# A change to a kernel

A Trainium2 kernel in raw Bass. Each change is traced through the code before it is run; then its result is given, and at the end why.

## The inputs

From the reference program:

~~~python
kernel_name = 'mk_recurrent_d1_jaxref_r8_7c90e2'
_drawn_inputs = setup_inputs
def setup_inputs(seed: int=0):
    np.random.seed(seed)
    _w = jnp.asarray
    def _L0_attn_setup():
        import jax, jax.numpy as jnp
        import numpy as np
        D_MODEL = 256
        NUM_HEADS = 16
        HEAD_DIM = D_MODEL // NUM_HEADS
        SCALE = HEAD_DIM ** (-0.5)
        ALPHA = 1.0
        key = jax.random.key(seed)
        ks = jax.random.split(key, 9)
        B, T = (2, 256)
        s = 0.02
        w = lambda k: jax.random.normal(k, (D_MODEL, D_MODEL), jnp.float32) * s
        b = lambda k: jax.random.normal(k, (D_MODEL,), jnp.float32) * s
        return {'x': jax.random.normal(ks[0], (B, T, D_MODEL), jnp.float32), 'q_w': w(ks[1]), 'q_b': b(ks[2]), 'k_w': w(ks[3]), 'k_b': b(ks[4]), 'v_w': w(ks[5]), 'v_b': b(ks[6]), 'o_w': w(ks[7]), 'o_b': b(ks[8])}
    _L0_attn_in = _L0_attn_setup()
    def _L0_ffn_setup():
        import jax, jax.numpy as jnp
        import numpy as np
        NUM_EXPERTS = 8
        HIDDEN = 256
        INTER = 256
        TOP_K = 2
        key = jax.random.key(seed)
        ks = jax.random.split(key, 7)
        hidden_states = jax.random.normal(ks[0], (4, 256, HIDDEN), dtype=jnp.float32)
        gate_w = jax.random.normal(ks[1], (HIDDEN, NUM_EXPERTS), dtype=jnp.float32) * 0.02
        fc1_w = jax.random.normal(ks[2], (NUM_EXPERTS, HIDDEN, INTER), dtype=jnp.float32) * 0.02
        fc1_b = jnp.zeros((NUM_EXPERTS, INTER), dtype=jnp.float32)
        fc2_w = jax.random.normal(ks[3], (NUM_EXPERTS, INTER, HIDDEN), dtype=jnp.float32) * 0.02
        fc2_b = jnp.zeros((NUM_EXPERTS, HIDDEN), dtype=jnp.float32)
        alpha = jax.random.normal(ks[4], (NUM_EXPERTS,), dtype=jnp.float32)
        return {'hidden_states': hidden_states, 'gate_w': gate_w, 'fc1_w': fc1_w, 'fc1_b': fc1_b, 'fc2_w': fc2_w, 'fc2_b': fc2_b, 'alpha': alpha}
    _L0_ffn_in = _L0_ffn_setup()
    _d = {'L0_attn_x': _L0_attn_in['x'], 'L0_attn_q_w': _L0_attn_in['q_w'], 'L0_attn_q_b': _L0_attn_in['q_b'], 'L0_attn_k_w': _L0_attn_in['k_w'], 'L0_attn_k_b': _L0_attn_in['k_b'], 'L0_attn_v_w': _L0_attn_in['v_w'], 'L0_attn_v_b': _L0_attn_in['v_b'], 'L0_attn_o_w': _L0_attn_in['o_w'], 'L0_attn_o_b': _L0_attn_in['o_b'], 'L0_ffn_gate_w': _L0_ffn_in['gate_w'], 'L0_ffn_fc1_w': _L0_ffn_in['fc1_w'], 'L0_ffn_fc1_b': _L0_ffn_in['fc1_b'], 'L0_ffn_fc2_w': _L0_ffn_in['fc2_w'], 'L0_ffn_fc2_b': _L0_ffn_in['fc2_b'], 'L0_ffn_alpha': _L0_ffn_in['alpha']}
    _x0 = _d['L0_attn_x']
    _d['L0_attn_x'] = jax.random.normal(jax.random.fold_in(jax.random.key(seed), 1), (4, 1024, 256), dtype=_x0.dtype)
    del _x0
    return _d
def setup_inputs(seed=0):
    import zlib
    import numpy as np
    out = dict(_drawn_inputs(seed))
    spreads = {'L0_ffn_fc1_b': (0.0, 0.8), 'L0_ffn_fc2_b': (0.0, 0.8)}
    factors = {'L0_attn_q_w': 8.0,
     'L0_attn_q_b': 8.0,
     'L0_attn_k_w': 8.0,
     'L0_attn_k_b': 8.0,
     'L0_attn_v_w': 8.0,
     'L0_attn_v_b': 8.0,
     'L0_attn_o_w': 8.0,
     'L0_attn_o_b': 8.0,
     'L0_ffn_gate_w': 8.0,
     'L0_ffn_fc1_w': 8.0,
     'L0_ffn_fc2_w': 8.0,
     'L0_ffn_alpha': 8.0}
    for name, (base, spread) in spreads.items():
        noise = np.random.default_rng([zlib.crc32(name.encode()), seed]).standard_normal(out[name].shape)
        drawn = base * np.exp(spread * noise) if base else spread * noise
        out[name] = jnp.asarray(drawn.astype(out[name].dtype))
    for name, factor in factors.items():
        out[name] = (out[name] * factor).astype(out[name].dtype)
    return out
~~~

## The kernel

This version passes the check below. Parts that the changes do not touch are left out, as marked.

~~~python
import concourse.bass as bass
from concourse import mybir
from contextlib import ExitStack
fp32 = mybir.dt.float32
bf16 = mybir.dt.bfloat16
f32r = mybir.dt.float32r
i32 = mybir.dt.int32
ALU = mybir.AluOpType
ACT = mybir.ActivationFunctionType
AX = mybir.AxisListType
P = 128
B, T, D = 4, 1024, 256
# ... lines 13 to 15 left out
KT = D // P
# ... lines 17 to 25 left out
K_PART = (0, 0, 1)
# ... lines 27 to 31 left out
SCORE_ROWS = DATA_ROWS + DECAY_ROWS
ALL_ROWS = SCORE_ROWS + NSPLIT
ROW_TILE = P // 2
SIDES_OF_ARRAY = 2
HP = HQ // SIDES_OF_ARRAY
assert ALL_ROWS <= ROW_TILE
HALF_P = P // 2
def pieces():
# ... lines 40 to 49 left out
    for groups, width in plan:
        for blocks in groups:
            for side in FIRST_SIDE:
                found.append((side, blocks, width))
    return found
FIRST_SIDE = (0, 1)
PIECES = pieces()
NP = len(PIECES)
def slices():
    whole = lambda jb, c: [[(jb, h, 0)] for h in range(HQ)]
    two = lambda jb, other, at_: [[(jb, h, 0), (other, h, at_)] for h in range(HQ)]
    shared = lambda jb: [[(jb, h, 0), (jb, h + SIDES_OF_ARRAY, BANK // 2)] for h in range(SIDES_OF_ARRAY)]
    plan = [(0, whole(0, 0)), (0, two(1, 3, 3 * P)), (0, shared(2))]
    plan += [(1, whole(jb, 1)) for jb in range(TB // 2 + 1)]
    plan += [(1, two(5, 7, 3 * P)), (1, shared(6))]
    return plan
GROUPS = slices()
NG = len(GROUPS)
HALVES = [(g, c, parts) for g, (c, units) in enumerate(GROUPS) for parts in units]
NU = len(HALVES)
END_OF = [sum(len(units) for _, units in GROUPS[:g + 1]) for g in range(NG)]
FIRST_OF_C = (0, [c for c, _ in GROUPS].index(1))
LAST_OF_C = (FIRST_OF_C[1] - 1, NG - 1)
NSLOT = 8
RING = 2 * NSLOT
def first_column(jb, c):
    return max(P * jb, c * BANK)
ITEMS_AFTER = (3, 1, 1, 1, 0, 0, 2, 2, 0, 1, 0, 2, 1, 1, 4, 0, 1, 0, 2, 1, 0, 2, 1, 0, 2, 1, 1, 1, 1, 2, 1, 0, 2, 0, 1, 1)
# ... lines 78 to 84 stand in the diff
BETWEEN_BATCHES = ((25, 27, 29), (NU + 5, NU + 6, NU + 8))
COUNTS_STEP = 22
MAXIMA_STEP = 26
PIECE_BANKS, SCORE_BANKS = 4, 3
LAST_BANKS = 6
OUT_BANK = 7
assert len(BATCH_AFTER) == len(ITEMS_BEFORE_BATCH) == NB and len(ITEMS_AFTER) == NU
SHARES_STEP = 27
COUNTS_AT = 20
ROUTE_FROM = 3
AHEAD = 14
AHEAD_OF_MAXIMA = 4
PACE = 2
STORE_BESIDE = 8
NLOAD = 2 * SIDES_OF_ARRAY * len(K_PART)
def stream(ahead, more=2):
# ... lines 101 to 103 left out
    return [item for item in items if item[1] <= more]
# ... lines 105 to 113 left out
LAST_ITEM = PRO + 1 + WIN * (NQ - 2) + len(stream(1, more=1))
# ... lines 115 to 128 left out
NORMALISE_BESIDE = {tile + n: (b, n) for b, tile in ((1, 12), (2, 31), (3, 50)) for n in range(A_PIECES)}
X_PAIRS_BESIDE = range(25, SLOTS, 3)
CT = BANK // P
CHUNKS = 2
assert CHUNKS * CT == TB
PLAIN = 1
HALF = CT // 2
TRANSPOSE_AT = (1, 2)
DECAYS_AT = (1, 4, 6)
assert len(DECAYS_AT) == AUG
WARMING = 16
AUG_AT = 16512
EXPERTS_AT = AUG_AT + 4 * 2 * AUG * HP * T
FIRST_BANK = (6, 3)
ZERO_TILES = E
KEY_WEIGHTS = ("wk", "kb")
# ... lines 145 to 151 stand in the diff
assert DEEP == PAIRS
AHEAD_OF_PRODUCT = 2
EARLY_FREE = 6
def skewed(stages, begin):
    for n in range(begin, SLOTS):
        for what, ahead in stages:
            if 0 <= n + ahead < SLOTS:
                what(n + ahead, (n + ahead) % STEP)
def first_item(q):
    return PRO + WIN * q + (q > 0)
def items_of(q):
    items = stream(1, more=NQ - 1 - q)
    return items[:COUNTS_AT] + [("counts", 0, 0)] + items[COUNTS_AT:] if q == 0 else items
def items_at(i, n):
    steps = 8 * CHUNKS * (B - PLAIN)
# ... lines 167 to 172 stand in the diff
    for m in range(AHEAD_OF_PRODUCT):
        ahead(m)
    for m in range(NT // 2):
        what(m)
        if m + AHEAD_OF_PRODUCT < NT // 2:
            ahead(m + AHEAD_OF_PRODUCT)
def attention_moe_kernel(nc, x, wqT, wkT, wvT, woT, qb, kb, vb, ob, gate, w1, b1, w2, b2, alpha,
                         ident_f, ident_b, mask_neg, mask_negT, before, k_rows, q_rows, numbers, empty_rows, out):
    x_t = x.rearrange("b (t p) d -> p (b t) d", p=P)
    out_t = out.rearrange("b (t p) d -> p (b t) d", p=P)
    ctx = ExitStack()
    with ctx:
        def sb(name, shape, dt=fp32):
            return ctx.enter_context(nc.sbuf_tensor(name, shape, dt))
        def sem(name):
            return ctx.enter_context(nc.semaphore(name))
# ... lines 189 to 219 left out
        key_rows = sb("key_rows", [P, 3 * HALF_P], bf16)
        query_rows = sb("query_rows", [P, 3 * HALF_P], bf16)
        key_mask = sb("key_mask", [P, HALF_P], bf16)
        query_mask = sb("query_mask", [P, HALF_P], bf16)
# ... lines 224 to 247 left out
        parts = [cut_parts()]
        last_parts = at[0]
        parts += [cut_parts()]
# ... lines 251 to 317 left out
        sums = sb("sums", [P, B, P])
        mxa = sb("mxa", [P, HQ, TB + TB // 2])
        msplit = sb("msplit", [P, NSPLIT * TB * HQ])
        mT = sb("mT", [NSPLIT * TB * HQ, P])
        veps = sb("veps", [P, CT])
        std = sb("std", [P, CT])
        rstd = sb("rstd", [P, CHUNKS, CT])
        shift = sb("shift", [P, CHUNKS, CT])
        ps = ctx.enter_context(nc.psum_tensor("ps", [P, 8 * BANK], fp32))
        def bank(n, k=1):
            return ps[:, n * BANK:(n + k) * BANK]
        def piece_bank(base, i):
            return bank((base + i) % PIECE_BANKS)
        def score_bank(q, i):
            return bank(i % LAST_BANKS) if is_last(q) else bank(PIECE_BANKS + i % SCORE_BANKS)
        def prob_slot(q, i):
# ... lines 334 to 347 stand in the diff
        passed = sem("passed")
        gap_ready = sem("gap_ready"); gexp_ready = sem("gexp_ready")
        picked = sem("picked"); counts_out = sem("counts_out"); shares_ready = sem("shares_ready")
        route_step = sem("route_step"); summed = sem("summed"); bases_ready = sem("bases_ready"); routed = sem("routed")
        zeros_set = sem("zeros_set"); pads_ready = sem("pads_ready"); xs_zero = sem("xs_zero")
        rows_ready = sem("rows_ready"); x_moved = sem("x_moved"); scattered = sem("scattered")
        row_taken = sem("row_taken")
        moe_w_in = sem("moe_w_in")
        ones_set = sem("ones_set"); vq_ready = sem("vq_ready")
        aug_in = [sem(f"aug_in{n}") for n in range(AUG)]
        piece_done = sem("piece_done"); piece_used = sem("piece_used")
        m_split = sem("m_split"); mT_ready = sem("mT_ready"); m_in = sem("m_in")
        s_done = sem("s_done"); exp_done = sem("exp_done")
        pv_done = sem("pv_done"); o_out = sem("o_out")
        o_stored = [sem(f"o_stored{c}") for c in range(2)]; sums_in = sem("sums_in"); inverse_ready = sem("inverse_ready")
        inverse_out = sem("inverse_out"); inverse_in = sem("inverse_in"); a_normed = sem("a_normed")
        xg_in = [sem(f"xg_in{n}") for n in range(CH)]
        t1_done = sem("t1_done"); xgT_out = sem("xgT_out"); l1_done = sem("l1_done"); h_out = sem("h_out")
        g_done = sem("g_done"); w1_ready = sem("w1_ready"); l2_done = sem("l2_done")
        y_out = sem("y_out"); y_stored = [sem(f"y_stored{n}") for n in range(STEP)]
        x_all_in = sem("x_all_in"); a_in = [sem(f"a_in{b}") for b in range(B)]
        ya_in = [sem(f"ya_in{n}") for n in range(DEEP_Y)]
# ... lines 370 to 376 stand in the diff
        at_num += NT
        is_ahead = num_sb[:, at_num:at_num + E * E].rearrange("p (e f) -> p e f", e=E)
        at_num += E * E
        tile_index = num_sb[:, at_num:at_num + SLOTS]
        at_num += SLOTS
        y_row_f = num_sb[:, at_num:at_num + 2 * NT]
        at_num += 2 * NT
        assert at_num == numbers.shape[1]
        def spread(ap, n):
            return bass.AP(ap.tensor, ap.offset, [list(x) for x in ap.ap] + [[0, n]])
        def over(ap, n):
            return bass.AP(ap.tensor, ap.offset, [list(ap.ap[0]), [0, n]] + [list(x) for x in ap.ap[1:]])
        def many_zeros(n):
            return bass.AP(zeros.tensor, zeros.offset, [list(zeros.ap[0]), [0, n], [1, D]])
        best, first, second, gap, gexp, where, norm, low = col
        block = ctx.enter_context(nc.Block())
        @block.sync
        def _(sp):
            for c in range(CHUNKS):
                sp.sem_inc(parts_out[c], 16 * 4)
                sp.sem_inc(xn_out[c], 16)
            def load_masks():
# ... lines 399 to 408 stand in the diff
            sp.dma_start(idf[:, :], ident_f).then_inc(ident_in, 16)
            loads = {"wk": (wk_sb[:, :, :], weights(wkT)), "wq": (wq_sb[:, :, :], weights(wqT)),
                     "qb": (qb_sb[:, :], qb), "kb": (kb_sb[:, :], kb), "vb": (vb_sb[:, :], vb),
                     "wv": (wvg_sb[:, :, 0:D], weights(wvT)), "gate": (wvg_sb[:, :, D:D + E], weights(gate)),
                     "before": (before_sb[:, :], before),
                     "num": (num_sb[:, :], numbers), "alpha": (alpha_sb[:, :], alpha),
                     "wo": (wo_sb[:, :, :], weights(woT)), "ob": (ob_sb[:, :], ob)}
            for name in KEY_WEIGHTS:
                sp.dma_start(*loads[name]).then_inc(key_in, 16)
            for name in WEIGHTS:
                sp.dma_start(*loads[name]).then_inc(weights_in, 16)
            sp.dma_start(xb[1], x_t[:, CT:CHUNKS * CT, :]).then_inc(x_second, 16)
            def store_normalised(i, b, c):
                sp.wait_ge(xn_ready, i + 1)
                sp.wait_ge(xn_half, 1)
                sp.dma_start(xn_t[:, bass.ds(TB * b + CT * c, CT), :], xnb[c]).then_inc(xn_out[c], 16)
            def chunk(b, c, more):
                i = CHUNKS * b + c
                if more == 0:
                    load_maxima(0, 0)
                for n, (side, m) in enumerate(SIDES):
# ... lines 430 to 447 stand in the diff
            def load_rows(q, n, g):
                part, side, of_array = g // (2 * SIDES_OF_ARRAY), g // SIDES_OF_ARRAY % 2, g % SIDES_OF_ARRAY
                aug, src, parts_ = ((k_aug, k_parts, K_PART), (q_aug, q_parts, Q_PART))[side]
                first = ROW_TILE * of_array + HD * part
                heads = src[parts_[part], bass.ts(q, QF), :].rearrange("(j r d) t -> r d j t", r=SIDES_OF_ARRAY, d=HD)
                sp.dma_start(aug[n][first:first + HD, :, :].bitcast(fp32), heads[of_array]).then_inc(aug_in[n], 16)
            def load_maxima(q, n):
                sp.wait_ge(mT_ready, q + 1)
                for s in range(NSPLIT):
                    for side in range(SIDES_OF_ARRAY):
                        row, count = ROW_TILE * side + SCORE_ROWS + s, HP * TB
                        dst = k_aug[n][row:row + 1, :, :].bitcast(fp32)
                        first = (SIDES_OF_ARRAY * s + side) * count
                        sp.dma_start(dst.rearrange("o h (t i) -> o (h t) i", t=TB), mT[first:first + count, :]
                                     ).then_inc(m_in, 16)
            def store_head(q, c, h):
# ... lines 464 to 480 left out
                sp.wait_ge(inverse_ready, hi)
                sp.dma_start(of_batches(inv_dram, lo, hi), sums[:, lo:hi, :]).then_inc(inverse_out, 16)
            def load_inverses(n, b, first, count):
                sp.wait_ge(inverse_out, 16 * n + 16)
                if b > 0:
                    sp.wait_ge(a_normed, b)
                per = P // HD
                for g in range(first, first + count):
                    row = inv_dram[KT * per * b + g:KT * per * b + g + 1, :]
                    sp.dma_start(inverse[HD * g:HD * (g + 1), :, :],
                                 bass.AP(row.tensor, row.offset, [[0, HD], [per * T, KT], [1, T]])
                                 ).then_inc(inverse_in, 16)
            def load_a(b):
                sp.dma_start(a_all[:, b, :, :], a_f[:, b, :, :]).then_inc(a_in[b], 16)
            for b in range(B):
# ... lines 496 to 506 stand in the diff
                        sp.wait_ge(s_done, NU * q + 1 + PACE * g // 2)
                        load_rows(q + 2, (n + 2) % AUG, g)
                    if g == STORE_BESIDE and q > 0:
                        store_half(q - 1, 1)
                store_half(q, 0)
                if q + 1 < NQ:
                    load_maxima(q + 1, (n + 1) % AUG)
            window(0, 0)
            per = E // ROUNDS
            for q in range(1, FIRST_TAIL):
                window(q, q % AUG)
                t, r = (q - 1) // AUG, (q - 1) % AUG
                if r < per:
                    e = per * t + r
                    for dst, src in ((w1_sb, w1), (w2_sb, w2)):
# ... lines 522 to 549 left out
            for n in range(CH, SLOTS):
# ... lines 551 to 569 left out
                if n in X_PAIRS_BESIDE:
                    if n == X_PAIRS_BESIDE[0]:
                        sp.wait_ge(s_done, NU * NQ + 1)
# ... lines 573 to 589 left out
        def _(pool):
            nc.gpsimd.memset(zeros, 0.0).then_inc(zeros_set, 1)
            for rows in (key_rows, query_rows):
                nc.gpsimd.memset(rows[:, :], 0.0).then_inc(masks_clear, 1)
            pool.wait_ge(masks_clear, 2)
            for side in range(SIDES_OF_ARRAY):
                row = slice(ROW_TILE * side, ROW_TILE * side + 1)
                nc.gpsimd.memset(key_rows[row, 0:HALF_P], 1.0).then_inc(masks_set, 1)
                nc.gpsimd.memset(query_rows[row, P:P + HALF_P], 1.0).then_inc(masks_set, 1)
                nc.gpsimd.memset(key_mask[row, :], NEG).then_inc(masks_set, 1)
                nc.gpsimd.memset(query_mask[row, :], NEG).then_inc(masks_set, 1)
            pool.wait_ge(masks_set, 4 * SIDES_OF_ARRAY)
# ... lines 602 to 607 left out
            pool.wait_ge(xn_half, 1)
            load_x_chunk(CHUNKS)
            pool.wait_ge(weights_in, 16 * len(WEIGHTS))
            for n, (w, two) in enumerate(((wvg_sb, wvg_two), (wq_sb, wq_two))):
                pool.wait_ge(weights_high, n + 2)
                nc.gpsimd.tensor_tensor(two[1], w[:, :, :], two[0].bitcast(fp32), ALU.subtract).then_inc(weights_low, 1)
            def load_decays(n):
                for side in range(SIDES_OF_ARRAY):
                    row = ROW_TILE * side + DATA_ROWS
# ... lines 617 to 643 left out
            pool.wait_ge(consts_in, 16 * NCONST)
# ... lines 645 to 658 left out
            def total(dst, src):
                n = src.shape[-1]
                while n > 2:
                    half = (n + 1) // 2
                    after(nc.gpsimd.tensor_tensor(src[:, :, 0:n - half], src[:, :, 0:n - half], src[:, :, half:n],
                                                  ALU.add))
                    n = half
# ... lines 666 to 691 left out
            def clear_pads(e, q):
# ... lines 693 to 696 left out
                pool.wait_ge(exp_done, NU * q + PADS_STEP + SCORE_BANKS + 1)
# ... lines 698 to 712 left out
            def scatter(q, k):
# ... lines 714 to 719 left out
                for s in range(count):
                    pool.wait_ge(exp_done, NU * q + BETWEEN_BATCHES[k][s] + SCORE_BANKS + 1)
# ... lines 722 to 750 left out
        def _(act):
# ... lines 752 to 755 left out
                act.wait_ge(var_ready, i + 1)
                nc.scalar.activation(std[:, :], veps[:, :], ACT.Sqrt).then_inc(std_ready, 1)
            def take_transposed(i, c, k):
                act.wait_ge(xpose_done, 2 * i + k + 3)
                nc.scalar.activation(xnT_high[c][:, k, :], bank(6), ACT.Copy).then_inc(xT_ready, 1)
            def normalise_first():
                act.wait_ge(rstd_ready, 1)
                act.wait_ge(xn_out[0], 16)
                for t in range(HALF):
                    ins = nc.scalar.activation(xnb[0][:, t, :], xb[0][:, t, :], ACT.Identity,
                                               bias=shift[:, 0, t:t + 1], scale=rstd[:, 0, t:t + 1])
                ins.then_inc(xn_ready, 1)
            def take_values(i, b, c, t):
                act.wait_ge(v_done, 4 * i + t + 1)
                nc.scalar.activation(v_all[:, bass.ts(b, HQ), CT * c + t, :],
                                     bank(7)[:, 0:D].rearrange("p (g f) -> p g f", f=QF), ACT.Copy)
# ... lines 772 to 778 stand in the diff
                                         bias=(kbs_sb, qb_sb)[side][:, m:m + 1]).then_inc(first_done, 1)
                    if n in TRANSPOSE_AT and more > 0:
                        take_transposed(i + 1, 1 - c, TRANSPOSE_AT.index(n))
                    take_values(i, b, c, n)
                    if n == 0 and more == 1:
                        act.wait_ge(rstd_ready, CHUNKS * B)
                        nc.scalar.activation(std[:, :], veps[:, :], ACT.Exp)
                    if n == 1 and more > 1:
                        roots(i + 2)
            roots(0)
            normalise_first()
            act.wait_ge(key_in, 16 * len(KEY_WEIGHTS))
            nc.scalar.activation(wk_two[0], wk_sb[:, :, :], ACT.Identity, scale=SCALE).then_inc(weights_high, 1)
            take_transposed(0, 0, 0)
            act.wait_ge(weights_in, 16 * len(WEIGHTS))
            nc.scalar.activation(wvg_two[0], wvg_sb[:, :, :], ACT.Copy).then_inc(weights_high, 1)
            nc.scalar.activation(wq_two[0], wq_sb[:, :, :], ACT.Copy).then_inc(weights_high, 1)
            act.wait_ge(bias_ready, 1)
            roots(1)
# ... lines 798 to 804 stand in the diff
                act.wait_ge(pv_done, batches_done(q, LAST_OF_C[c]))
                nc.scalar.activation(oT[:, BANK * c:BANK * (c + 1)], bank(OUT_BANK), ACT.Copy).then_inc(o_out, 1)
# ... lines 807 to 813 stand in the diff
                    act.wait_ge(s_done, NU * q + i + 2)
                    nc.scalar.activation(prob_slot(q, i), score_bank(q, i), ACT.Exp).then_inc(exp_done, 1)
                    for c in range(2):
                        of = q + (i - EVACUATE[c]) // NU
                        if i == EVACUATE[c] % NU and 0 <= of and (of, c) < (NQ - 2, 1):
                            evacuate(of, c)
                    if i == SHARES_STEP and first:
                        act.wait_ge(gap_ready, 1)
                        nc.scalar.activation(gexp, gap, ACT.Exp).then_inc(gexp_ready, 1)
            window(0, first=True)
            for q in range(1, NQ):
                window(q)
            nc.scalar.activation(std[:, :], veps[:, :], ACT.Gelu)
            def x_evacuate(n, j):
                act.wait_ge(t1_done, n + 1 + CH)
                nc.scalar.activation(xgT[j % CH], bank(j % 2)[:, 0:D], ACT.Copy).then_inc(xgT_out, 1)
# ... lines 830 to 860 left out
        def _(dve):
# ... lines 862 to 864 left out
            def statistics(i, b, c):
                if i == 1:
                    dve.wait_ge(x_second, 16)
# ... lines 868 to 871 left out
                for t in range(CT):
                    if i == 0 and t % HALF == 0:
                        dve.wait_ge(x_half[t // HALF], 16)
# ... lines 875 to 893 left out
            def rest(i, c, n):
                side, m = SIDES[n]
                dve.wait_ge(first_done, 4 * i + n + 1)
                nc.vector.scalar_tensor_tensor(parts[c][n][:, 1, :].bitcast(f32r), bank(4 + n % 2),
                                               (kbs_sb, qb_sb)[side][:, m:m + 1], parts[c][n][:, 0, :],
                                               ALU.add, ALU.subtract).then_inc(proj_out, 1)
            def chunk(b, c, more, item=lambda n: None):
                i = CHUNKS * b + c
                for n in range(4):
                    item(2 * n)
                    rest(i, c, n)
                    if n in TRANSPOSE_AT and more > 0:
                        take_low(i + 1, 1 - c, TRANSPOSE_AT.index(n), bank(6))
                    item(2 * n + 1)
                    if n == 0 and more > 1:
                        statistics(i + 2, b + 1, c)
                    if n == 3 and more > 1:
# ... lines 911 to 913 left out
            def reduce_piece(s, banks, piece):
                dve.wait_ge(piece_done, s + 1)
                side, blocks, width = PIECES[piece]
# ... lines 917 to 919 left out
                if n == 1:
                    head = HP * side + blocks[0][2]
                    dst = mxa[:, head:head + 1, cols[0]]
                    src = src.rearrange("p (h j) -> p h j", h=1)
                elif cols[0] == cols[-1]:
                    dst = mxa[:, HP * side:HP * (side + 1), cols[0]]
                    src = src.rearrange("p (h j) -> p h j", h=HP)
                else:
                    step = cols[-1] - cols[0]
                    dst = mxa[:, HP * side:HP * (side + 1), cols[0]:cols[-1] + 1:step].rearrange("p h t -> p t h")
# ... lines 930 to 940 left out
            def take_maxima(q, s, banks):
                dve.wait_ge(piece_done, s + 1)
                if q > 0:
                    dve.wait_ge(m_in, 16 * NSPLIT * SIDES_OF_ARRAY * q)
# ... lines 945 to 973 left out
            ins.then_inc(xn_half, 1)
            dve.wait_ge(key_in, 16 * len(KEY_WEIGHTS))
            nc.vector.tensor_scalar(kbs_sb[:, :], kb_sb[:, :], SCALE, None, ALU.mult).then_inc(bias_ready, 1)
            dve.wait_ge(weights_high, 1)
            nc.vector.scalar_tensor_tensor(wk_two[1], wk_sb[:, :, :], SCALE, wk_two[0].bitcast(fp32),
                                           ALU.mult, ALU.subtract).then_inc(wk_low, 1)
            dve.wait_ge(xpose_done, 4)
            dve.wait_ge(xT_ready, 1)
            nc.vector.tensor_copy(xnT_high[0][:, 1, :], bank(FIRST_BANK[1])).then_inc(xT_ready, 1)
            for k in range(KT):
                take_low(0, 0, k, bank(FIRST_BANK[k]))
            statistics(1, 0, 1)
            inverse_roots(1, 1)
            for b in range(PLAIN):
                for c in range(CHUNKS):
                    chunk(b, c, (B - b) * CHUNKS - c - 1)
            ahead_of_windows = iter(list(enumerate(stream(0))))
            def next_items(i):
# ... lines 992 to 999 stand in the diff
                for c in range(CHUNKS):
                    chunk(b, c, (B - b) * CHUNKS - c - 1, next_items(CHUNKS * (b - PLAIN) + c))
            step = [0]
            def after(ins):
                step[0] += 1
                ins.then_inc(gate_step, 1)
            def settled():
                dve.wait_ge(gate_step, step[0])
            index = over(e_index, NT)
            def choose(values, top, chosen):
                after(nc.vector.tensor_reduce(top, values, AX.X, ALU.max))
                yield
                settled()
                after(nc.vector.tensor_tensor(gat[0], values, spread(top, E), ALU.is_lt))
                yield
# ... lines 1015 to 1083 left out
                settled()
                after(nc.vector.tensor_scalar(past, e_index, float(P), float(SLOTS * P), ALU.mult, ALU.add))
                yield
                settled()
                after(nc.vector.scalar_tensor_tensor(past, rows_of_all, 0.5, past, ALU.mult, ALU.add))
                yield
                settled()
                after(nc.vector.tensor_tensor(past, past, upto, ALU.mult))
                yield
                settled()
                after(nc.vector.tensor_tensor(pad_f, pad_f, past, ALU.max))
                yield
                settled()
                nc.vector.tensor_copy(pad_slot[:, :], pad_f).then_inc(pads_ready, 1)
            def follow(q, beside=iter(()), begin=0, every=1):
                for i, item in enumerate(items_of(q)):
# ... lines 1100 to 1105 stand in the diff
            for q in range(3, NQ - 1):
                follow(q)
            def evacuate(q, c):
                dve.wait_ge(o_stored[c], 16 * 2 * HQ * q)
                dve.wait_ge(pv_done, batches_done(q, LAST_OF_C[c]))
                nc.vector.tensor_copy(oT[:, BANK * c:BANK * (c + 1)], bank(OUT_BANK)).then_inc(o_out, 1)
            evacuate(NQ - 2, 1)
            evacuate(NQ - 1, 0)
            dve.wait_ge(sums_in, 16)
            for b in range(B - 1):
                invert_sums(b)
            def take_first_weights(n):
                e = dve.value_load(tile_expert[0:1, bass.ds(n, 1)], min_val=0, max_val=E - 1)
                nc.vector.tensor_copy(w1_now[n], w1_sb[:, bass.ds(e * KT, KT), :]).then_inc(w1_ready, 1)
            def x_evacuate_first(n):
                dve.wait_ge(t1_done, n + 1 + CH)
# ... lines 1122 to 1207 left out
        @block.tensor
        def _(pe):
            pe.sem_inc(xpose_done, 2)
            pe.sem_inc(s_done, 1)
            pe.sem_inc(t1_done, CH)
            def transposes(i, c, k):
                if i > 0:
                    pe.wait_ge(xT_low, 2 * i + k)
                else:
                    pe.wait_ge(xn_half, 1)
                pe.wait_ge(xn_ready, i + 1)
                for t in range(CT):
                    ins = nc.tensor.transpose(bank(6 if i > 0 else FIRST_BANK[k])[:, t * P:(t + 1) * P], xnb[c][:, t, k * P:(k + 1) * P], idf[:, :])
                ins.then_inc(xpose_done, 1)
            def project(i, c, n):
                side, m = SIDES[n]
                pe.wait_ge(xT_ready, 2 * i + 2)
                pe.wait_ge(proj_out, 4 * i + n + 1)
                weights = (wk_two, wq_two)[side]
                for s, (w, xT) in enumerate(((weights[0], xnT_high[c]), (weights[1], xnT_high[c]), (weights[0], xnT_low[c]))):
                    if s == 1 and i == 0 and m == 0:
                        if side == 0:
                            pe.wait_ge(wk_low, 1)
                        else:
                            pe.wait_ge(weights_low, 2)
                    if s == 2 and n == 0:
                        pe.wait_ge(xT_low, 2 * i + 2)
                    for k in range(KT):
                        ins = nc.tensor.matmul(bank(4 + n % 2), w[:, k, m * P:(m + 1) * P], xT[:, k, :],
                                               start=(s == 0 and k == 0), stop=(s == 2 and k == KT - 1))
                ins.then_inc(proj_done, 1)
            def values(i, c, t):
                pe.wait_ge(v_out, 4 * i + t)
                if i == 0 and t == 0:
                    pe.wait_ge(weights_low, 1)
                for s, (xT, w) in enumerate(((xnT_high[c], wvg_two[0]), (xnT_high[c], wvg_two[1]), (xnT_low[c], wvg_two[0]))):
                    for k in range(KT):
                        ins = nc.tensor.matmul(bank(7)[:, 0:D + E], xT[:, k, t * P:(t + 1) * P], w[:, k, :],
                                               start=(s == 0 and k == 0), stop=(s == 2 and k == KT - 1))
                ins.then_inc(v_done, 1)
            def chunk(b, c, more=B * CHUNKS, item=lambda n: None):
                i = CHUNKS * b + c
                for n in range(4):
                    project(i, c, n)
                    item(2 * n)
                    if n in TRANSPOSE_AT and more > 0:
# ... lines 1254 to 1259 left out
            pe.wait_ge(ident_in, 16)
            for k in range(KT):
                transposes(0, 0, k)
            for b in range(PLAIN):
                for c in range(CHUNKS):
                    chunk(b, c, (B - b) * CHUNKS - c - 1)
            def mask_blocks(rows, mask, later, sooner, out_, first, step, count):
                for half, stationary in enumerate((sooner, later)):
                    begin = first + HALF_P * half
                    cols = [list(out_.ap[0]), [step, count], [1, HALF_P]]
                    dst = bass.AP(out_.tensor, out_.offset + begin, cols)
                    ins = nc.tensor.matmul(dst, stationary[rows, :], over(mask[rows, :], count),
                                           start=False, stop=(half == 1))
                return ins
            def send_piece(n, s, banks, piece):
                side, blocks, width = PIECES[piece]
                rows = rows_of(side, SCORE_ROWS)
                diagonal = blocks[0][1] + width == P * (blocks[0][0] + 1)
                pe.wait_ge(piece_used, s + 1)
                for at_, (ib, lo, hp) in enumerate(blocks):
                    ins = nc.tensor.matmul(banks[:, at_ * width:(at_ + 1) * width],
                                           k_aug[n][rows, hp, ib * P:(ib + 1) * P],
                                           q_aug[n][rows, hp, lo:lo + width], start=(at_ == 0),
                                           stop=(at_ == len(blocks) - 1 and not diagonal))
                if diagonal:
                    ins = mask_blocks(rows_of(side, ROW_TILE), key_mask, key_rows[:, 0:P], key_rows[:, HALF_P:],
# ... lines 1286 to 1298 left out
            def send(q, n, s, banks, item):
# ... lines 1300 to 1304 left out
                else:
                    if piece == 0:
                        pe.wait_ge(aug_in[(n + d) % AUG], 192 * ((q + d) // AUG) + 192)
                        if q + d < AUG:
                            pe.wait_ge(decays_in[q + d], 16 * 2 * SIDES_OF_ARRAY)
                    send_piece((n + d) % AUG, s, banks, piece)
            def half_unit(q, n, i):
# ... lines 1312 to 1314 left out
                if not is_last(q):
                    pe.wait_ge(exp_done, NU * q + i + 1)
                elif i >= PIECE_BANKS:
                    pe.wait_ge(exp_done, NU * q + i + 1 + SCORE_BANKS - LAST_BANKS)
# ... lines 1319 to 1321 left out
                side = parts_[0][1] % SIDES_OF_ARRAY
                rows = rows_of(side, ALL_ROWS)
                diagonal = [col0 for jb, h, col0 in parts_ if P * jb >= c * BANK]
                for jb, h, col0 in parts_:
                    lo, hi = first_column(jb, c), (c + 1) * BANK
                    ins = nc.tensor.matmul(out_[:, col0:col0 + hi - lo],
                                           q_aug[n][rows, h // SIDES_OF_ARRAY, jb * P:(jb + 1) * P],
                                           k_aug[n][rows, h // SIDES_OF_ARRAY, lo:hi], start=(col0 == 0),
                                           stop=(col0 == parts_[-1][2] and not diagonal))
                if diagonal:
                    ins = mask_blocks(rows_of(side, ROW_TILE), query_mask, query_rows[:, 0:P], query_rows[:, HALF_P:],
# ... lines 1333 to 1344 left out
            def send_batch(q, n, b):
# ... lines 1346 to 1350 left out
                pe.wait_ge(exp_done, NU * q + END_OF[BATCHES[b][-1]] + SCORE_BANKS)
# ... lines 1352 to 1354 left out
            def window(q, n, base, items, first=False):
# ... lines 1356 to 1363 left out
                pe.wait_ge(m_in, 16 * NSPLIT * SIDES_OF_ARRAY * (q + 1))
                batch_after = LAST_BATCH_AFTER if is_last(q) else BATCH_AFTER
                for i in range(NU):
                    half_unit(q, n, i)
                    count = ITEMS_AFTER[i] + (first and i == COUNTS_STEP)
                    if i in batch_after:
                        b = batch_after.index(i)
                        send_items(ITEMS_BEFORE_BATCH[b])
                        send_batch(q, n, b)
                        send_items(count - ITEMS_BEFORE_BATCH[b])
                    elif NU + i in BATCH_AFTER and not first:
                        b = BATCH_AFTER.index(NU + i)
                        send_items(ITEMS_BEFORE_BATCH[b])
                        send_batch(q - 1, (n - 1) % AUG, b)
                        send_items(count - ITEMS_BEFORE_BATCH[b])
                    else:
                        send_items(count)
            ahead_of_windows = iter(list(enumerate(stream(0))))
            def next_items(i):
                def after_step(n):
# ... lines 1384 to 1390 stand in the diff
            for b in range(PLAIN, B):
# ... lines 1392 to 1397 stand in the diff
                pe.wait_ge(xg_in[j % CH], 16 * (n // CH) + 16)
                for k in range(KT):
                    ins = nc.tensor.transpose(bank(j % 2)[:, k * P:(k + 1) * P], xg[j % CH][:, k * P:(k + 1) * P],
                                              idf[:, :])
                ins.then_inc(t1_done, 1)
            chosen = {}
            def second_expert(n, j):
                chosen[2] = pe.value_load(tile_expert[0:1, bass.ds(n, 1)], min_val=0, max_val=E - 1)
            def hidden(n, j):
                pe.wait_ge(xgT_out, n + 3)
                pe.wait_ge(w1_ready, n + 1)
                pe.wait_ge(h_out, n + 1)
                for m in range(KT):
                    for k in range(KT):
                        ins = nc.tensor.matmul(bank(2 + j % 2)[:, m * P:(m + 1) * P],
                                               w1_now[j % 2][:, k, m * P:(m + 1) * P], xgT[j % CH][:, k * P:(k + 1) * P],
# ... lines 1414 to 1459 left out
def kernel(**inputs):
# ... lines 1461 to 1463 left out
    def rows(n, m):
# ... lines 1465 to 1480 left out
    numbers = np.concatenate([rows(shape_numbers, P), y_rows], axis=1)
    args = {
# ... lines 1483 to 1489 left out
        "vb": rows(block_("L0_attn_v_b"), P),
        "ob": rows(block_("L0_attn_o_b"), P),
# ... lines 1492 to 1496 left out
        "b2": rows(block_("L0_ffn_fc2_b"), P),
        "alpha": rows(block_("L0_ffn_alpha"), P),
        "ident_f": np.eye(P, dtype=np.float32),
        "ident_b": np.eye(P).astype(bf),
        "mask_neg": np.where(low, 0.0, NEG).astype(bf),
        "mask_negT": np.where(low.T, 0.0, NEG).astype(bf),
# ... lines 1503 to 1518 left out
~~~

## The check

Each version is built for the chip and then run in the instruction-level simulator with its race detector on. The run must end, and the outputs must be finite and agree with the reference within bounds. A version can fail by a data race, a semaphore race, a deadlock, NaN or inf, wrong values, a read of memory that it has not written, or a refusal by the build. The simulator fills memory that was never written with NaN and refuses most reads of bytes that still belong to an earlier tile.

## Change 1, to the kernel above

~~~diff
--- before.py
+++ after.py
@@ -78,7 +78,7 @@
 BATCHES = ((0,), (1, 2), (3,), (4,), (5,), (6,), (7,), (8,), (9,))
 NB = len(BATCHES)
 BATCH_AFTER = (9, 12, 16, 20, 24, 32, 34, NU + 1, NU + 4)
-LAST_BATCH_AFTER = (6, 11, 15, 19, 23, 27, 31, NU - 1)
+LAST_BATCH_AFTER = (7, 13, 18, 22, 26, 30, 33, NU - 1)
 ITEMS_BEFORE_BATCH = (1, 1, 1, 1, 1, 1, 3, 0, 0)
 EVACUATE = (12, NU + 6)
 BATCH_OF = {g: b for b, groups in enumerate(BATCHES) for g in groups}
@@ -145,7 +145,8 @@
 WEIGHTS = ("wq", "qb", "wv", "gate")
 CONSTS = ("later", "sooner", "ones_row", "ones_col")
 LATE_CONSTS = ("num", "before", "alpha", "wo", "ob", "vb")
-NCONST = SIDES_OF_ARRAY * len(CONSTS) + len(LATE_CONSTS)
+NMASK = SIDES_OF_ARRAY * len(CONSTS)
+NCONST = len(LATE_CONSTS)
 DEEP = 4
 DEEP_Y = 8
 PAIRS = TB // 2
@@ -167,6 +168,8 @@
     at = 8 * i + n
     count = lambda k: max(0, -(-(k - SKIP) * PRO // (steps - SKIP)))
     return count(at + 1) - count(at)
+def parts_stored(b):
+    return 16 * (4 * (b + 1) - 2 * (b > 0))
 def is_last(q):
     return isinstance(q, int) and q == NQ - 1
 def in_turn(ahead, what):
@@ -334,14 +337,14 @@
             return probs[(NU * q + i) % RING]
         def rows_of(side, count):
             return slice(ROW_TILE * side, ROW_TILE * side + count)
-        ident_in = sem("ident_in"); key_in = sem("key_in"); x_second = sem("x_second"); x_half = [sem(f"x_half{n}") for n in range(2)]; xn_half = sem("xn_half"); weights_in = sem("weights_in"); consts_in = sem("consts_in")
+        ident_in = sem("ident_in"); key_in = sem("key_in"); x_second = sem("x_second"); x_half = [sem(f"x_half{n}") for n in range(2)]; xn_half = sem("xn_half"); weights_in = sem("weights_in"); masks_in = sem("masks_in"); consts_in = sem("consts_in")
         bias_ready = sem("bias_ready")
         x_in = [sem(f"x_in{c}") for c in range(CHUNKS)]; rstd_ready = sem("rstd_ready")
         var_ready = sem("var_ready"); std_ready = sem("std_ready"); xn_ready = sem("xn_ready")
         xn_out = [sem(f"xn_out{c}") for c in range(CHUNKS)]
         weights_high = sem("weights_high"); wk_low = sem("wk_low"); weights_low = sem("weights_low"); xT_low = sem("xT_low"); xpose_done = sem("xpose_done"); xT_ready = sem("xT_ready")
         proj_done = sem("proj_done"); first_done = sem("first_done"); proj_out = sem("proj_out"); masks_clear = sem("masks_clear"); masks_set = sem("masks_set"); decays_in = [sem(f"decays_in{n}") for n in range(AUG)]
-        parts_out = [sem(f"parts_out{c}") for c in range(CHUNKS)]
+        parts_out = [sem(f"parts_out{c}") for c in range(CHUNKS)]; first_parts_out = [sem(f"first_parts_out{c}") for c in range(CHUNKS)]
         v_done = sem("v_done"); v_out = sem("v_out")
         ln_step = sem("ln_step"); gate_step = sem("gate_step")
         m_step = sem("m_step")
@@ -370,7 +373,7 @@
         vb_turned = sem("vb_turned"); vb_out = sem("vb_out"); vb_done = sem("vb_done"); ob_step = sem("ob_step"); ob_split = sem("ob_split"); s_proj = sem("s_proj"); y_scaled = sem("y_scaled")
         gsum_done = sem("gsum_done"); silu_done = sem("silu_done"); sg_done = sem("sg_done")
         fin_done = sem("fin_done"); stored = sem("stored")
-        SIDES = [(side, m) for side in range(2) for m in range(KT)]
+        SIDES = [(side, m) for m in range(KT) for side in range(2)]
         e_index = num_sb[:, 0:E]
         at_num = E
         multiples = num_sb[:, at_num:at_num + NT]
@@ -399,10 +402,10 @@
                 sp.wait_ge(masks_clear, 2)
                 for side in range(SIDES_OF_ARRAY):
                     rows = slice(ROW_TILE * side + 1, ROW_TILE * (side + 1))
-                    sp.dma_start(key_mask[rows, :], mask_neg[0:HALF_P - 1, 0:HALF_P]).then_inc(consts_in, 16)
-                    sp.dma_start(query_mask[rows, :], mask_negT[1:HALF_P, 0:HALF_P]).then_inc(consts_in, 16)
-                    sp.dma_start(key_rows[rows, HALF_P:P], ident_b[0:HALF_P - 1, 0:HALF_P]).then_inc(consts_in, 16)
-                    sp.dma_start(query_rows[rows, HALF_P:P], ident_b[1:HALF_P, 0:HALF_P]).then_inc(consts_in, 16)
+                    sp.dma_start(key_mask[rows, :], mask_neg[0:HALF_P - 1, 0:HALF_P]).then_inc(masks_in, 16)
+                    sp.dma_start(query_mask[rows, :], mask_negT[1:HALF_P, 0:HALF_P]).then_inc(masks_in, 16)
+                    sp.dma_start(key_rows[rows, HALF_P:P], ident_b[0:HALF_P - 1, 0:HALF_P]).then_inc(masks_in, 16)
+                    sp.dma_start(query_rows[rows, HALF_P:P], ident_b[1:HALF_P, 0:HALF_P]).then_inc(masks_in, 16)
             weights = lambda w: w.rearrange("(k p) n -> p k n", p=P)
             for n in range(2):
                 sp.dma_start(xb[0][:, HALF * n:HALF * (n + 1), :], x_t[:, HALF * n:HALF * (n + 1), :]).then_inc(x_half[n], 16)
@@ -430,18 +433,20 @@
                     sp.wait_ge(proj_out, 4 * i + n + 3)
                     dst = (k_parts, q_parts)[side]
                     sp.dma_start(dst[:, bass.ds(b * D + m * P, P), c * BANK:(c + 1) * BANK].rearrange("s p t -> p s t"),
-                                 parts[c][n]).then_inc(parts_out[c], 16)
-                    if b == PLAIN and c == 0 and n < 2:
-                        if n == 0:
-                            for half in range(CHUNKS):
-                                sp.wait_ge(parts_out[half], 16 * 4 * (PLAIN + 1))
-                        for g in range(NLOAD // 2 * n, NLOAD // 2 * (n + 1)):
-                            load_rows(0, 0, g)
-                    if n == (1 if b == PLAIN and c == 0 else 0) and more > 0:
+                                 parts[c][n]).then_inc(first_parts_out[c] if b == 0 and m == 0 else parts_out[c], 16)
+                    if n == 0 and more > 0:
                         store_normalised(i + 1, b + c, 1 - c)
                     if b in (PLAIN + 1, PLAIN + 2) and c == 0:
+                        if b == PLAIN + 2 and n == 0:
+                            for half in range(CHUNKS):
+                                sp.wait_ge(parts_out[half], parts_stored(1))
                         for g in range(NLOAD // 4 * n, NLOAD // 4 * (n + 1)):
                             load_rows(b - PLAIN, b - PLAIN, g)
+                if b == 0 and c == 1:
+                    for half in range(CHUNKS):
+                        sp.wait_ge(first_parts_out[half], 16 * 2)
+                    for g in range(NLOAD):
+                        load_rows(0, 0, g)
             sp.wait_ge(xn_ready, 1)
             sp.wait_ge(xn_half, 1)
             store_normalised(0, 0, 0)
@@ -496,11 +501,12 @@
                 for c in range(CHUNKS):
                     chunk(b, c, (B - b) * CHUNKS - c - 1)
                     if b == 0 and c == 0:
+                        load_masks()
+                    if b == PLAIN + 1 and c == 1:
                         for name in LATE_CONSTS:
                             sp.dma_start(*loads[name]).then_inc(consts_in, 16)
-                        load_masks()
             for c in range(CHUNKS):
-                sp.wait_ge(parts_out[c], 16 * 4 * (B + 1))
+                sp.wait_ge(parts_out[c], parts_stored(B))
             def window(q, n):
                 for g in range(NLOAD):
                     if 0 < q < NQ - 2:
@@ -772,7 +778,9 @@
                 nc.scalar.activation(logits[:, TB * b + CT * c + t, :], bank(7)[:, D:D + E], ACT.Copy).then_inc(v_out, 1)
             def chunk(b, c, more):
                 i = CHUNKS * b + c
-                act.wait_ge(parts_out[c], 64 * b + 64)
+                act.wait_ge(parts_out[c], parts_stored(b))
+                if b == 1:
+                    act.wait_ge(first_parts_out[c], 16 * 2)
                 for n, (side, m) in enumerate(SIDES):
                     act.wait_ge(proj_done, 4 * i + n + 1)
                     nc.scalar.activation(parts[c][n][:, 0, :].bitcast(f32r), bank(4 + n % 2), ACT.Identity,
@@ -798,7 +806,7 @@
             for b in range(B):
                 for c in range(CHUNKS):
                     chunk(b, c, (B - b) * CHUNKS - c - 1)
-            act.wait_ge(parts_out[0], 16 * 4 * (B + 1))
+            act.wait_ge(parts_out[0], parts_stored(B))
             def evacuate(q, c):
                 if q > 0:
                     act.wait_ge(o_stored[c], 16 * 2 * HQ * q)
@@ -807,7 +815,7 @@
             def window(q, first=False):
                 for i in range(NU):
                     if first and i == RING // 2:
-                        act.wait_ge(parts_out[1], 16 * 4 * (B + 1))
+                        act.wait_ge(parts_out[1], parts_stored(B))
                     before_ = NU * q + i - RING
                     if before_ >= 0 and (i == 0 or HALVES[before_ % NU][0] != HALVES[(before_ - 1) % NU][0]):
                         act.wait_ge(pv_done, batches_done(before_ // NU, HALVES[before_ % NU][0]))
@@ -992,8 +1000,6 @@
                 def after_step(n):
                     for _ in range(items_at(i, n)):
                         s, item = next(ahead_of_windows)
-                        if s == 0:
-                            dve.wait_ge(consts_in, 16 * NCONST)
                         follow_item(0, 0, s, item)
                 return after_step
             for b in range(PLAIN, B):
@@ -1100,6 +1106,7 @@
                     if i >= begin and (i - begin) % every == 0:
                         next(beside, None)
                     follow_item(q, first_item(q), i, item)
+            dve.wait_ge(consts_in, 16 * NCONST)
             follow(0, choose_experts(), ROUTE_FROM)
             follow(1, place_bases(), every=2)
             follow(2, place_tiles(), every=2)
@@ -1384,7 +1391,7 @@
                     for _ in range(items_at(i, n)):
                         s, item = next(ahead_of_windows)
                         if s == 0:
-                            pe.wait_ge(consts_in, 16 * NCONST)
+                            pe.wait_ge(masks_in, 16 * NMASK)
                             pe.wait_ge(masks_set, 4 * SIDES_OF_ARRAY)
                         send(0, 0, s, piece_bank(s, 0), item)
                 return after_step
@@ -1392,6 +1399,7 @@
                 for c in range(CHUNKS):
                     chunk(b, c, (B - b) * CHUNKS - c - 1, next_items(CHUNKS * (b - PLAIN) + c))
             pe.wait_ge(ones_set, AUG)
+            pe.wait_ge(consts_in, 16 * NCONST)
             for q in range(NQ):
                 window(q, q % AUG, first_item(q), items_of(q), first=q == 0)
             def x_transpose(n, j):
~~~

### Trace

1. The diff in order.
- `LAST_BATCH_AFTER`: new PE positions for the last window's batches.
- `NMASK` is 2*4 = 8; `NCONST` becomes 6.
- `parts_stored(b)` is a new count on `parts_out`.
- New semaphores are `masks_in` and `first_parts_out[c]`.
- `SIDES` goes from (0,0),(0,1),(1,0),(1,1) to (0,0),(1,0),(0,1),(1,1). This alters which weights, and which of `k_parts` and `q_parts`, belong to each n.
- Mask DMAs count on `masks_in`.
- Part stores of batch 0 with m == 0 count on `first_parts_out`. The `load_rows` calls for q = 0 move to the end of chunk (0,1), and those for q = 2 get a wait.
- `load_masks` is called alone after chunk (0,0); late constants load after chunk (2,1).
- ACT waits use `parts_stored`, plus `first_parts_out` at b = 1.
- DVE and PE wait `consts_in` later. PE waits `masks_in` at s == 0.

2. Last-window batches. The unit counts are 4,4,2 for c = 0 and 5*4,4,2 for c = 1, so NU = 36. Batch ends are 4, 10, 14, 18, 22, 26, 30, 34, 36. The first eight are sent after half units 7, 13, 18, 22, 26, 30, 33, 35, so each batch's scores are already issued. Can the 16-slot ring starve? ACT at i = 20 needs unit 4 (batch 1, sent after 13). At 26 it needs unit 10 (batch 2, after 18), and at 34 unit 18 (batch 4, after 26). PE runs at most six units ahead of ACT through `LAST_BANKS`, so each send is reachable. The previous window's tail batches sit at i = 1 and 4, before 7. There is no cycle here.

3. Counts on `parts_out[c]`. SP adds 64 at the start. Batch 0 adds 32 (n = 2, 3), giving 96 = `parts_stored(1)`. Batch 1 adds 64, giving 160 = `parts_stored(2)`. At the end 96 + 3*64 = 288 = `parts_stored(4)`. `first_parts_out[c]` reaches 32, which is 16*2. The counts agree.

4. Can batch 1's increments meet the 96 wait? ACT waits for 96 and for `first_parts_out` at 32 before writing `parts` in batch 1. Batch 1's stores follow through `proj_out`, so every increment up to 96 precedes them. At b = 2 the value 160 needs all of batch 1's stores. Reuse of `parts` is closed by these waits.

5. Are the DRAM rows stored before `load_rows`? Four heads of 16 make QF = 64. q = 0 and q = 1 read rows 0..127, which are m = 0 of batch 0. SP waits 32 on both `first_parts_out` before loading q = 0, and q = 1 loads later on the same queue, so that wait covers it. q = 2 reads rows 128..191, m = 1 of batch 0, covered by the `parts_stored(1)` wait at b = 3, n = 0. Later windows follow `parts_stored(B)`.

6. `store_normalised(i + 1, ...)` now runs at n == 0 for i = 2 as well. It waits on `xn_ready`, and no later increment from the SP queue is needed for that; this closes on `sp.wait_ge(xn_ready, i + 1)`.

7. Masks. Eight DMAs give 128 = 16 * `NMASK`. PE waits for 128 and for `masks_set` at 8 before the first piece. Its first masked matmul is inside that piece, so the masks are ordered.

8. Late constants. Six DMAs give 96 = 16 * 6. PE waits before the windows, DVE before `follow(0, ...)`, and Pool on its own line. Pool's work around its wait, the body of `follow_item`, and any overlay of these buffers are left out, so whether the later load starves something is not decided by printed lines.

9. The `SIDES` order against the first weights. On ACT: `wk_two[0]` gives `weights_high` 1, then `take_transposed(0, 0, 0)` increments `xT_ready`. Only afterwards does it write `wvg_two[0]` (`weights_high` 2) and `wq_two[0]` (`weights_high` 3). Which wait orders the PE's first read of `wq_two[0]`?

10. Before the change side 1 first appeared at n = 2. `pe.wait_ge(proj_out, 4 * i + n + 1)` was then a wait for 3. SP's store of n = 0 waits for `proj_out` 3, so the semaphore starts at 2 and 3 means that `rest(0, 0, 0)` is done. That waits for `first_done` 1, which ACT increments in `chunk`, behind its `wq_two[0]` instruction on an in-order queue. The chain closed the read.

11. After the change n = 1 has side 1, m = 0. By hand, `project(0, 0, 1)`:
- `xT_ready` >= 2: one increment comes from ACT's `take_transposed`, before the `wq_two[0]` write; the other is DVE's copy.
- `proj_out` >= 2: met by the initial value.
- s = 0 then issues `nc.tensor.matmul(bank(5), w[:, k, 0:P], xT[:, k, :])` with w = `wq_two[0]`.
- `pe.wait_ge(weights_low, 2)` stands under `if s == 1 and i == 0 and m == 0`, after both s = 0 matmuls. It protects `wq_two[1]`, and `wq_two[0]` only for later reads.

12. Does something earlier on PE close it? `project(0, 0, 0)` waits for `wk_low` 1 (DVE after `weights_high` 1) and `xT_low` 2 (DVE's low parts). Neither follows ACT's third weights instruction. If `values(0, 0, 0)` stands between the two projections, it waits for `weights_low` 1. That is Pool's first subtract, which waited `weights_high` >= 2, meaning `wvg_two[0]` only. The value 3 is required only for `weights_low` 2. The rest of PE's `chunk` body is left out, but ACT's chunk work for n = 0 is not required by any printed wait ahead of this matmul.

13. Is the program order of ACT any help? The Trainium skill's architecture overview states that the engines run independent streams and synchronise only through semaphores. ACT's write of `wq_two[0]` and PE's read have no semaphore chain. The `weights_in` DMA wait on ACT shows the write can also be late, while PE needs only `wk` data for n = 0.

14. Other effects of the order. `qb_sb` at n = 1 is read by ACT after `weights_in`, and by DVE after `first_done` 2. Banks remain 4 + n % 2. Those are ordered.

15. Weighing. The counts, stores, masks and batch positions hold. The `wq_two[0]` read at the first n = 1 projection has no order with the ACT write that produces it, early in the run and on every schedule as an unordered pair. If a schedule brought the read first, it would meet unwritten bytes, but the missing order is the first expected report. The remaining doubt is the omitted lines of PE's `chunk`. The forecast is a data race on `wq_two[0]`.

Verdict before the run: it fails with a data race (chance of passing: 12 in 100).

### Result

The version failed with a data race.

~~~text
RaceCondition: Single-core race (core 0)
READ(split_room_53) without proper synchronization with prior op WRITE(split_room_53) which is Activation instruction #7, but this READ is only synchronized with Activation instructions through #6.
Prior Instruction I-2430 : ACT Activation out=[dt.float32r@split_room_53_set+1024:[[8192, 128], [1, 512]]] in=[dt.float32@wq_sb_set:[[512, 128], [1, 512]], 0, 1, 0] func=ActivationFunctionType.Copy  update:S[weights_high]++1
Current Instruction I-10724 :  PE Matmult wait:S[proj_out]>=2 out=[dt.float32@ps_set+2560:[[4096, 128], [1, 512]]] in=[dt.float32r@split_room_53_set+3104:[[8192, 128], [1, 512]], dt.float32r@split_room_53_set+1024:[[8192, 128], [1, 128]]] start_tensor_calc=True stop_tensor_calc=False tile_size=(128, 128) tile_position=(0, 0) 
~~~

## Trying a fix

Steps 9 to 12 found this fault. The PE Matmult that waits `proj_out` >= 2 reads the bytes ACT instruction #7 wrote from `wq_sb` with `weights_high`++1; PE is synchronized through ACT #6 only. The read needs a PE wait for `weights_high` 3.

~~~diff
--- before.py
+++ after.py
@@ -1231,4 +1231,6 @@
                 pe.wait_ge(xT_ready, 2 * i + 2)
                 pe.wait_ge(proj_out, 4 * i + n + 1)
+                if i == 0 and side == 1 and m == 0:
+                    pe.wait_ge(weights_high, 3)
                 weights = (wk_two, wq_two)[side]
                 for s, (w, xT) in enumerate(((weights[0], xnT_high[c]), (weights[1], xnT_high[c]), (weights[0], xnT_low[c]))):
~~~

ACT's third increment of `weights_high` comes from the write of `wq_two[0]`, and the wait stands before the first s = 0 matmul that reads it. ACT reaches that write after `take_transposed(0, 0, 0)`, whose transposes PE has already issued, so no cycle forms. All three increments are ACT's, in order. The remaining risk is a second fault behind this one: the late `consts_in` load, the earlier `load_rows` for q = 0, or omitted lines. Chance of passing: 80 in 100.

The patched version passed the check.

The run confirms that PE's wait for `weights_high` 3 removes the reported race, and that no second fault shows in this check; the patched version was not run on a chip. The patch cures the fault: it orders the first read of `wq_two[0]` after its write and undoes no line of the change. It newly holds back only the two `s == 0` matmuls of that projection and what PE issues between them and the guard: the `s == 1` matmuls already wait for `weights_low` 2, which Pool gives only after `weights_high` 3.

## Why change 1 failed

The rule that decides the case is that engines run independent streams and are ordered only through semaphores, as the Trainium skill's architecture overview states. Before the change side 1 began at n = 2, and a wait meant for the reuse of a PSUM bank covered the weights by way of `rest(0, 0, 0)` and `first_done` 1. A chip can be harmed, because PE may read incomplete weights; how often was not measured.

The trace in hindsight. The forecast was right. Steps 10 and 11 decided it, and they hold: the lost wait for `proj_out` 3, and a guard placed only at `s == 1`.

Step 13 overreaches in "shows the write can also be late". The message has PE ordered through #6, the copy into `wvg_two[0]`, which already follows ACT's `weights_in` wait. Only the copy into `wq_two[0]` itself is open.

Step 12 rested in part on left-out lines of PE's `chunk` and said so; the message's "only synchronized with Activation instructions through #6" agrees with its conditional about `values`.

The counts in step 3 recompute as 64, 96, 160 and 288, and the batch ends in step 2 as 4, 10, 14, 18, 22, 26, 30, 34, 36. The patched version adds only one wait and passes, so the late constants that step 8 left open, and the moves of steps 2 to 7, raise no fault in this check.

To carry over. When a change reorders the sequence in which operands are first used, list for each first read the semaphore chain that used to cover it, including chains through waits meant for something else. Check too that an explicit guard precedes the first matmul of a split product, not only the second.
